# A change to a kernel

A Trainium2 kernel in raw Bass. Each change is traced through the code before it is run; then its result is given, and at the end why.

## The inputs

From the reference program:

~~~python
kernel_name = 'mk_decoder_postln_d1_seqx_r4_98a34b'
~~~

The reference program's inputs, by name, type and shape:

~~~text
x: float32 [4, 512, 256]
ctx_1024: float32 [4, 512, 256]
L0_attn_w_in: float32 [128, 256]
L0_attn_w_out: float32 [256, 128]
L0_attn_w_gate: float32 [256, 256]
L0_attn_b_gate: float32 [256]
L0_attn_log_decay: float32 [64]
L0_attn_frequency: float32 [64]
L0_attn_coupling: float32 [4, 16, 16]
L0_attn_w_mlp1: float32 [1024, 256]
L0_attn_b_mlp1: float32 [1024]
L0_attn_w_mlp2: float32 [256, 1024]
L0_attn_b_mlp2: float32 [256]
L0_attn_ln1_g: float32 [256]
L0_attn_ln1_b: float32 [256]
L0_attn_ln2_g: float32 [256]
L0_attn_ln2_b: float32 [256]
L0_xattn_wq_w: float32 [256, 256]
L0_xattn_wq_b: float32 [256]
L0_xattn_wk_w: float32 [256, 256]
L0_xattn_wk_b: float32 [256]
L0_xattn_wv_w: float32 [256, 256]
L0_xattn_wv_b: float32 [256]
L0_xattn_wo_w: float32 [256, 256]
L0_xattn_wo_b: float32 [256]
L0_ffn_Wr: float32 [48, 256]
L0_ffn_W1: float32 [48, 4, 256, 256]
L0_ffn_b1: float32 [48, 4, 256]
L0_ffn_W2: float32 [48, 4, 256, 64]
L0_ffn_b2: float32 [48, 4, 64]
~~~

## The kernel

This version passes the check below. Parts that the changes do not touch are left out, as marked.

~~~python
from contextlib import ExitStack
import numpy as np
import concourse.bass as bass
from concourse import mybir
F32 = mybir.dt.float32
BF16 = mybir.dt.bfloat16
U32 = mybir.dt.uint32
I32 = mybir.dt.int32
ALU = mybir.AluOpType
ACT = mybir.ActivationFunctionType
AX = mybir.AxisListType
P = 128
B, T, D = 4, 512, 256
TT = T // P
KT = D // P
NK = 64
C = 64
NCH = T // C
CH, CK = 4, 16
MLP = 1024
MT = MLP // P
NH, HD = 16, 16
GH = 4
NG = NH // GH
NPC = 3
NPR = 6
SK = NPR * HD
SX = SK + GH * NPC
K_PIECES = (0, 1, 2, 0, 1, 0)
Q_PIECES = (0, 0, 0, 1, 1, 2)
NRD = len(K_PIECES) + len(Q_PIECES)
VW = 32
E, S = 48, 4
M2 = 256
KO = D // S
CAP = int(1.5 * B * T / E)
NP = E // 2
RING = 6
APART = 18
KEPT = 2
SUMS_IN = [(0, 1), (2, 7), (3, 4), (5, 6)]
W1C = 2 * KT * S * M2
W2C = 2 * S * (M2 // P) * KO
ARENA = 21120
EPS = 1e-5
# ... lines 46 to 49 left out
LAST_IN_BANK = [max(n + 1 for n in range(NG * NSH) if n % 3 == u) for u in range(3)]
# ... lines 51 to 53 left out
MID = 2
def _cut(tiles, cuts):
    banks = [(i, n, heads) for i in tiles
             for n, heads in enumerate(SHARED_Q[i], sum(len(q) for q in SHARED_Q[:i]))]
    return banks[:cuts[0]], banks[cuts[0]:cuts[1]], banks[cuts[1]:]
SCORED = [_cut(tiles, cuts) for tiles, cuts in zip(TILES_OF, CUTS)]
TASKS = {
    (0, 0): ([("query_in", 0, 1), ("query_in", 1, 1)], [], [], []),
    (0, 2): ([], [("bias", 0, 0)], [], []),
    (0, 3): ([], [("query", 0, 1)], [("query", 1, 1)], [("heads", 1, -1)]),
    (1, 0): ([("key", 0, 1)], [], [], []),
    (1, 1): ([("output", 0, -1)], [("split_q", 0, 1)], [("key", 1, 1)], []),
    (1, 3): ([], [], [("output", 1, -1), ("split_k", 0, 1)], [("stats", 0, -1)]),
    (2, 0): ([("value", 0, 1)], [], [], []),
# ... lines 68 to 74 stand in the diff
HIDDEN = (4, 5, 0, 1)
TWO_PI_HI = 6.28125
TWO_PI_LO = 2 * np.pi - 6.28125
ROUND = 12582912.0
V_G1, V_B1, V_G2, V_B2, V_BM, V_DEC, V_FRQ, V_K, V_Q = 0, 2, 4, 6, 8, 16, 17, 18, 20
VCOLS = 22
R_GATE, R_M2, R_V, R_O = (256 * n for n in range(4))
RCOLS = 4 * 256
class Signal:
    def __init__(self, sem, per, unit=1):
        self.s, self.per, self.unit = sem, per, unit
    def now(self, b, k):
        return (b * self.per + (self.per + k)) * self.unit
    def before(self, b, k):
        return (b * self.per + k) * self.unit
def build(nc, x, ctx_in, w_in, w_gate, w_out, coupling, w_mlp1, w_mlp2, w_q, w_kv, w_o, w_r,
          vecs, rows, b1, b2, experts, out):
    x2_rows = nc.dram_tensor("x2_rows", (B * T, D), F32, kind="Internal").ap()
    sums = nc.dram_tensor("sums", (4 * B * T, D), F32, kind="Internal").ap()
    b2_rows = nc.dram_tensor("b2_rows", (NP, NPC, 2, D), BF16, kind="Internal").ap()
    pieces = nc.dram_tensor("pieces", (2, NPC, KT, P, T), BF16, kind="Internal").ap()
    stack = ExitStack()
    with stack:
        def sb(name, shape, dt=F32):
            return stack.enter_context(nc.sbuf_tensor(name, shape, dt))
        def sem(name):
            return stack.enter_context(nc.semaphore(name))
        def signal(name, per, unit=1):
            return Signal(sem(name), per, unit)
        PS = stack.enter_context(nc.psum_tensor("PS", [P, 8 * 512], F32))
        def bank(n, k=1):
            return PS[:, n * 512:(n + k) * 512]
        X = sb("X", [P, B * TT, D])
        Y = sb("Y", [P, B * TT, D])
        A = sb("arena", [P, ARENA])
        ring_a = sb("ring_a", [P, 3, W1C + W2C])
        ident = sb("ident", [P, P])
        identb = sb("identb", [P, P], BF16)
        cos_t = sb("cos_t", [P, C])
        sin_t = sb("sin_t", [P, C])
        sin_u = sb("sin_u", [P, C])
        vec = sb("vec", [P, VCOLS])
        row = sb("row", [P, 6 * D])
        wq_s = sb("wq_s", [P, KT, D])
        wkv_s = sb("wkv_s", [P, KT, 2 * D])
        wo_s = sb("wo_s", [P, KT, D])
        wr_s = sb("wr_s", [P, KT, 64])
        stats = sb("stats", [P, TT, 6])
        mv = sb("mv", [P, TT, 2])
        ve = sb("ve", [P, TT])
        rstd = sb("rstd", [P, TT])
        mhalf = sb("mhalf", [P, TT])
        causal = sb("causal", [P, P], BF16)
        Mx = sb("Mx", [P, 2, TT, GH])
        Mr = sb("Mr", [P, TT, GH])
        nst = sb("nst", [P, 2, TT, GH, NPC], BF16)
        own = sb("own", [P, GH])
        zrow = sb("zrow", [P, D])
        rden = sb("rden", [P, TT, GH])
        used = [0]
        def carve(n):
            a = used[0]
            used[0] += n
            assert used[0] <= ARENA, used
            return A[:, a:a + n]
        wm1_s = carve(KT * MLP).rearrange("p (k n) -> p k n", k=KT)
        wm2_s = carve(MT * D).rearrange("p (k n) -> p k n", k=MT)
        xT2 = carve(KT * T).rearrange("p (k n) -> p k n", k=KT)
        xn = carve(TT * D).rearrange("p (t n) -> p t n", t=TT)
        wi_s = carve(KT * P).rearrange("p (k n) -> p k n", k=KT)
        wg_s = carve(KT * D).rearrange("p (k n) -> p k n", k=KT)
        wc_s = carve(D)
        wout_s = carve(D)
# ... lines 148 to 166 left out
        QTs = carve(NH * T // 2).bitcast(BF16).rearrange("p (h n) -> p h n", h=NH)
        pbs = carve(2 * GH * T)
        pb = [pbs[:, n * GH * T:(n + 1) * GH * T].rearrange("p (h n) -> p h n", h=GH)
# ... lines 170 to 175 left out
        kp = carve(NPC * KT * T // 2).bitcast(BF16).rearrange("p (c k n) -> p c k n", c=NPC, k=KT)
# ... lines 177 to 179 left out
        qp = over[:, 0:NPC * KT * T // 2].bitcast(BF16)\
            .rearrange("p (c k n) -> p c k n", c=NPC, k=KT)
        qr = over[:, NPC * KT * T // 2:NPC * KT * T // 2 + KT * T]\
# ... lines 183 to 189 left out
        assert NPC * KT * T // 2 + KT * T <= W1C
# ... lines 191 to 221 left out
        pair_of = yr[0:2 * NPC, 2432:2496].bitcast(BF16)
# ... lines 223 to 225 left out
        b2_s = [x_flat[0:2 * NPC, 2048 + n * D:2048 + n * D + D // 2].bitcast(BF16)
                for n in range(RING)]
        b2_f = over[0:E, W1C:W1C + D]
        b2_p = over[0:E, W1C + D:W1C + D + NPC * D // 2].bitcast(BF16)\
            .rearrange("p (c n) -> p c n", c=NPC)
        flat = [m[:, :, :].rearrange("p k n -> p (k n)") for m in (wkv_s, wq_s, wo_s)] + [row]
        free = [(m, a) for m in flat for a in range(0, m.shape[1], D)]
        def reuse():
            m, a = free.pop(0)
# ... lines 235 to 283 left out
        kpr = signal("kpr", KT)
        qpr = signal("qpr", KT)
        ksa = signal("ksa", KT + 1)
        ksd = signal("ksd", KT + 1)
        qsa = signal("qsa", KT + 1)
        qsd = signal("qsd", KT + 1)
        k_out = signal("k_out", 1, 16)
        q_out = signal("q_out", 1, 16)
        kq_in = [signal(f"kq_in{g}", NRD, 16) for g in range(NG)]
        ones = sem("ones")
        owns = sem("owns")
        vpr = signal("vpr", 2)
        vev = signal("vev", 2)
        smm = signal("smm", NG * NSH)
# ... lines 298 to 304 stand in the diff
        pvs = signal("pvs", NG * TT)
        oev = signal("oev", NG)
        otp = signal("otp", NG)
        odv = signal("odv", NG * 2)
        o2t = signal("o2t", KT)
        o2e = signal("o2e", KT)
        omm = signal("omm", 2)
        ln4 = signal("ln4", 2 + 3 * TT)
        rs4 = signal("rs4", 2)
        x2t = signal("x2t", KT)
        x2e = signal("x2e", KT)
        lgm = signal("lgm", 1)
        lge = signal("lge", 1)
        x2o = signal("x2o", 2, 16)
# ... lines 319 to 347 left out
        three = sem("three")
        fjoin = sem("fjoin")
        flast = sem("flast")
        fnorm = sem("fnorm")
        fstat = sem("fstat")
        fvar = sem("fvar")
        froot = sem("froot")
        fout = sem("fout")
        stored = sem("stored")
        vset = sem("vset")
        pool_held = sem("pool_held")
        dve_held = sem("dve_held")
        offs = sem("offs")
        b2_in = sem("b2_in")
        b2_split = sem("b2_split")
        b2_out = sem("b2_out")
        VALUES, CHOSEN, SHIFTED, ROWS, WEIGHED, TOPK = 22, 31, 33, 34, 39, 40
        CONSTS, SETUP, ANGLES = 11, 10, 9
        def final_sum(b, t):
            at = bank(SUMS_IN[b][t // 2])
            return at[:, (t % 2) * D:(t % 2 + 1) * D]
            return bank(b - 1, 2).rearrange("p (t d) -> p t d", d=D)
        def logit_rows(b):
            return slice(64, P) if isinstance(b, int) and b >= 2 else slice(0, 64)
        def chain(p):
            return (p % 2, p // 2) if p < APART else (0, p - APART // 2)
        x_v = x.rearrange("b (t p) d -> b p t d", p=P)
        ctx_v = ctx_in.rearrange("b (k p) t -> b p k t", p=P)
        pieces_v = [pieces[n].rearrange("c k p t -> p c k t") for n in range(2)]
        out_v = out.rearrange("b (t p) d -> p (b t) d", p=P)
        x2_v = x2_rows.rearrange("(p b t) d -> b p t d", p=P, b=B)
        sums_v = sums.rearrange("(a p b t) d -> a b p t d", p=P, b=B, a=4)
        sums_all = sums.rearrange("(a p n) d -> a p n d", p=P, a=4)
        def wide(ap, n):
            return ap.unsqueeze(1).to_broadcast([ap.shape[0], n, ap.shape[1]])
        spare_banks = [5, 7]
        score_banks, exp_banks = (0, 1, 2), (3, 4)
        def spare(k):
            return bank(spare_banks[k % 2])
        def slots(b, do, first=False, last=False):
            for g in range(NG):
                prev = (b, g - 1) if g > 0 else None if first else (b - 1, NG - 1)
                then = (b, g + 1) if g + 1 < NG else None if last else (b + 1, 0)
# ... lines 391 to 398 left out
        late = [(name, 0, k) for *_, name, k, ahead in IN_TIME if name == "value" and ahead > 0]
        finish = [(name, B - 1, k) for *_, name, k, ahead in IN_TIME if ahead < 0]
        halves = (slice(0, NK), slice(NK, P)), (slice(NK, P), slice(0, NK))
        block = stack.enter_context(nc.Block())
        @block.sync
        def _(sp):
# ... lines 405 to 415 left out
            sp.dma_start(row[:, R_M2:RCOLS], rows[:, R_M2:].to_broadcast([P, RCOLS - R_M2]))\
# ... lines 417 to 435 left out
            sp.wait_ge(consts, CONSTS)
            for a in range(1, 4):
                sp.dma_start(sums_all[a], wide(zrow[:], B * TT)).then_inc(zsum, 16)
# ... lines 439 to 453 left out
            def key_out(b):
                sp.wait_ge(ksd.s, ksd.now(b, KT + 1))
                sp.dma_start(pieces_v[0], kp).then_inc(k_out.s, 16)
            def query_out(b):
                sp.wait_ge(qsd.s, qsd.now(b, KT + 1))
                sp.dma_start(pieces_v[1], qp).then_inc(q_out.s, 16)
            def pieces_in(b, g, n, dst, runs, landed):
                heads = slice(GH * g, GH * g + GH)
                at = GH * (g % 2)
                if g == 0:
                    sp.wait_ge(landed.s, landed.now(b, 1))
                for r, c in enumerate(runs):
                    part = pieces[n, c, g // 2].rearrange("(d h) t -> d h t", d=HD)[:, at:at + GH, :]\
                        .rearrange("d h t -> d (h t)")
                    sp.dma_start(dst[HD * r:HD * r + HD, heads, :].rearrange("p h t -> p (h t)"),
# ... lines 469 to 472 left out
            def queries_in(b, g):
                sp.wait_ge(stm.s, stm.before(b, (g + 1) * NSH))
                pieces_in(b, g, 1, QTs, Q_PIECES, q_out)
            def outputs(b):
                sp.wait_ge(ln4.s, ln4.now(b, 2 + 3 * TT))
# ... lines 478 to 483 left out
            sp.wait_ge(b2_split, 2 * NPC - 1)
            for c in range(NPC):
# ... lines 486 to 489 left out
            sp.wait_ge(b2_out, 16 * NPC)
# ... lines 491 to 546 left out
            for b in range(B):
                tiles = slice(b * TT, (b + 1) * TT)
# ... lines 549 to 565 left out
        @block.gpsimd
        def _(pool):
            for g in (rs1, res, rs2, rs3):
                pool.sem_inc(g.s, g.per)
            pool.sem_inc(yrot.s, yrot.per + 1)
            step = [0]
            def const(ins):
                step[0] += 1
                ins.then_inc(consts, 1)
            def settle():
                pool.wait_ge(consts, step[0])
            const(pool.memset(ident[:], 0.0))
            const(pool.memset(identb[:], 0.0))
            const(pool.memset(causal[:], 0.0))
            const(pool.memset(mhalf[:], -0.5))
            const(pool.memset(zrow[:], 0.0))
            const(pool.memset(decay, 1.0))
            const(pool.iota(ph_i, pattern=[[1, C]], base=0, channel_multiplier=0))
            settle()
            for m in (ident, identb):
                const(pool.affine_select(out=m[:], in_=m[:], compare_op=ALU.not_equal, fill=1.0,
                                         base=0, pattern=[[-1, P]], channel_multiplier=1))
            const(pool.affine_select(out=causal[:], in_=causal[:],
                                     compare_op=ALU.is_ge, fill=NEG, base=0,
                                     pattern=[[-1, P]], channel_multiplier=1))
            settle()
            const(pool.memset(decay.rearrange("p (n c) -> p n c", c=C)[:, :, C - 1:C], 0.0))
            def root(norm, rs, b, k):
                pool.wait_ge(norm.s, norm.now(b, k))
                pool.sem_inc(pool_held, 1)
                pool.tensor_scalar(ve[:], mv[:, :, 1], EPS, None, ALU.add).then_inc(rs.s, 1)
                pool.wait_ge(rs.s, rs.now(b, 1))
                pool.tensor_tensor(rstd[:], ve[:], mhalf[:], ALU.pow).then_inc(rs.s, 1)
            def rotated(b):
# ... lines 600 to 602 left out
                pool.tensor_tensor(yc.rearrange("p (n c) -> p n c", c=C), y3,
                                   wide(cos_t[:], NCH), ALU.mult).then_inc(yrot.s, 1)
            def ahead(b):
# ... lines 606 to 612 left out
                pool.tensor_tensor(xb, xb, wide(row[:, R_M2:R_M2 + D], TT), ALU.add)\
# ... lines 614 to 630 left out
            for c in range(NPC):
                pool.tensor_copy(b2_p[:, c, :], b2_f).then_inc(b2_split, 1)
                pool.wait_ge(b2_split, 2 * c + 1)
                if c + 1 < NPC:
                    pool.tensor_tensor(b2_f, b2_f, b2_p[:, c, :], ALU.subtract)\
# ... lines 636 to 644 left out
            for g in range(NG):
                if g == 2:
                    pool.wait_ge(m2.s, m2.now(B - 1, 1))
                pool.tensor_copy(KTs[SK:SX, GH * g:GH * g + GH, :],
                                 own[SK:SX, :].unsqueeze(2).to_broadcast([SX - SK, GH, T]))\
                    .then_inc(ones, 1)
            pool.wait_ge(ones, NG)
# ... lines 652 to 655 left out
            def with_bias(b):
# ... lines 657 to 659 left out
                pool.tensor_tensor(xb, xb, wide(row[:, R_O:R_O + D], TT), ALU.add)\
                    .then_inc(xob.s, 1)
            def pool_slot(b, g, j, prev, then, *steps):
                pool.wait_ge(exq.s, exq.now(b, g * NSH + FIRST[j] + len(SHARED[j])))
                pool.sem_inc(pool_held, 1)
                pool.affine_select(out=pb[j % 2][:, :, 0:P], in_=pb[j % 2][:, :, 0:P],
                                   compare_op=ALU.is_ge, fill=0.0, base=0,
                                   pattern=[[0, GH], [1, P]], channel_multiplier=-1)\
                    .then_inc(msk.s, 1)
                for name, c, k in steps[0] + steps[1] + steps[2] + steps[3]:
                    if name == "bias":
                        with_bias(c)
                    elif name == "stats":
                        root(ln4, rs4, c, 2 + 2 * TT)
# ... lines 674 to 677 left out
            root(ln4, rs4, B - 1, 2 + 2 * TT)
# ... lines 679 to 684 left out
            for c in range(NPC):
# ... lines 686 to 689 left out
            lo = slice(0, 64)
# ... lines 691 to 732 left out
            for b in range(2):
                tiles = slice(b * TT, (b + 1) * TT)
# ... lines 735 to 739 left out
            for b in range(B - 1):
                tiles = slice(b * TT, (b + 1) * TT)
# ... lines 742 to 748 left out
                pool.tensor_tensor(fshift[:, tiles], fmv[:, tiles, 0], frstd[:, tiles], ALU.mult)\
                    .then_inc(froot, 1)
                pool.wait_ge(froot, 4 * b + 3)
                pool.tensor_scalar(fshift[:, tiles], fshift[:, tiles], -1.0, None, ALU.mult)\
                    .then_inc(froot, 1)
            last = slice((B - 1) * TT, B * TT)
# ... lines 755 to 758 left out
            pool.tensor_tensor(fshift[:, last], fshift[:, last], frstd[:, last], ALU.mult)\
                .then_inc(froot, 1)
        @block.vector
        def _(dve):
# ... lines 763 to 778 left out
            def norm(sig, rs, src, dst, first, b, before=None):
                tile = lambda t: src[:, first + t, :]
                dve.wait_ge(rs.s, rs.now(b, 2))
                if before is not None:
                    dve.wait_ge(*before)
                for t in range(TT):
                    dve.tensor_scalar(dst(t), tile(t),
                                      mv[:, t, 0:1], rstd[:, t:t + 1],
                                      ALU.subtract, ALU.mult).then_inc(sig.s, 1)
# ... lines 788 to 797 left out
            dve.wait_ge(consts, CONSTS)
            dve.wait_ge(w_vec, 16)
            link(dve.tensor_copy(ph, ph_i))
            link(dve.tensor_scalar(ph, ph, vec[:, V_FRQ:V_FRQ + 1], None, ALU.mult))
            turns, angle = rot2[:, 0:2 * C], rot2[:, 2 * C:4 * C]
            sine, cosine = slice(0, C), slice(C, 2 * C)
            for at, turn in (sine, 0.0), (cosine, 0.25):
                link(dve.tensor_scalar(turns[:, at], ph, float(1 / (2 * np.pi)), turn, ALU.mult,
                                       ALU.add))
            link(dve.tensor_scalar(turns, turns, ROUND, ROUND, ALU.add, ALU.subtract))
            norm(ln1, rs1, X, lambda t: xn1[:, t, :], 0, 0, (xt1.s, xt1.before(0, 1)))
            by_turn = lambda m: m.rearrange("p (n c) -> p n c", c=C)
            link(dve.scalar_tensor_tensor(by_turn(angle), by_turn(turns), -TWO_PI_HI, wide(ph, 2),
                                          ALU.mult, ALU.add))
            link(dve.scalar_tensor_tensor(angle, turns, -TWO_PI_LO, angle, ALU.mult, ALU.add))
# ... lines 813 to 815 left out
            assert step[0] == ANGLES, step
            dve.wait_ge(trig, 1)
            link(dve.tensor_scalar(decay, decay, mag, None, ALU.mult))
            assert step[0] == SETUP, step
            def rotate(b):
                ps0 = bank(2).rearrange("p (n c) -> p n c", c=C)
                dve.wait_ge(beta.s, beta.now(b, 1))
                dve.tensor_tensor(rot.rearrange("p (n c) -> p n c", c=C), ps0,
                                  wide(cos_t[:], NCH), ALU.mult).then_inc(rots.s, 1)
                for to, at in halves:
                    dve.tensor_tensor(rot2.rearrange("p (n c) -> p n c", c=C)[to], ps0[at],
                                      wide(sin_u[at, :], NCH), ALU.mult).then_inc(rots.s, 1)
# ... lines 828 to 831 left out
                dve.tensor_tensor_scan(ysc[:, ::-1], decay[:, ::-1], rot[:, ::-1], 0.0,
                                       ALU.mult, ALU.add).then_inc(rots.s, 1)
# ... lines 834 to 837 left out
            def crossed(b):
                dve.wait_ge(rots.s, rots.now(b, 6))
                y3, ys3 = (m.rearrange("p (n c) -> p n c", c=C) for m in (ysc, ys))
                for to, at in halves:
                    dve.tensor_tensor(ys3[to], y3[at], wide(sin_t[at, :], NCH), ALU.mult)\
                        .then_inc(yrot.s, 1)
            def both_parts(b):
                dve.wait_ge(rots.s, rots.now(b, 6))
                y3, yc3, ys3 = (m.rearrange("p (n c) -> p n c", c=C) for m in (ysc, yc, ys))
                dve.tensor_tensor(yc3, y3, wide(cos_t[:], NCH), ALU.mult).then_inc(yrot.s, 1)
                dve.wait_ge(trig, 7)
                for to, at in halves:
                    dve.tensor_tensor(ys3[to], y3[at], wide(sin_t[at, :], NCH), ALU.mult)\
# ... lines 851 to 854 left out
            def gate_in(b):
# ... lines 856 to 858 left out
                dve.tensor_tensor(gz, bank(6, 2).rearrange("p (t n) -> p t n", t=TT),
                                  wide(row[:, R_GATE:R_GATE + D], TT), ALU.add)\
                    .then_inc(gpre.s, 1)
            def gate_out(b):
                dve.wait_ge(gact.s, gact.now(b, 1))
                dve.wait_ge(hmm.s, hmm.now(b, 1))
                dve.tensor_tensor(hg, bank(2, 2).rearrange("p (t n) -> p t n", t=TT), gz,
                                  ALU.mult).then_inc(hgs.s, 1)
# ... lines 867 to 893 left out
                ln_mid(b)
            ln_in_statistics(1)
            dve.wait_ge(trig, 5)
            rotate(0)
            both_parts(0)
            gate_in(0)
            ln_in_norm(1)
            gate_out(0)
            residual(0)
            ln_mid(0)
            with dve.Fori(0, B - 2) as b:
                recurrence(b + 1)
                ln_out(b)
                ln_out_norm(b)
# ... lines 908 to 914 stand in the diff
                              .rearrange("p (h c) -> p h c", h=GH), AX.X, ALU.add)\
                .then_inc(owns, 1)
            dve.wait_ge(res.s, res.now(B - 1, 1))
            def rest(read, done, parts, left, bias):
                def step(b, m):
                    dve.wait_ge(read.s, read.now(b, m + 1))
                    dve.wait_ge(done.s, done.before(b, KT + 1))
                    dve.scalar_tensor_tensor(left[:, m, :], spare(m), vec[:, bias + m:bias + m + 1],
                                             parts[:, 0, m, :], ALU.add, ALU.subtract)\
                        .then_inc(done.s, 1)
                return step
            def last_piece(read, done, parts, left):
                def step(b, k):
                    dve.wait_ge(read.s, read.now(b, KT + 1))
                    dve.wait_ge(done.s, done.now(b, KT))
                    dve.tensor_tensor(parts[:, 2], left, parts[:, 1], ALU.subtract)\
                        .then_inc(done.s, 1)
                return step
            def dve_value(b, m):
# ... lines 934 to 937 left out
                for t in range(TT):
                    ins = dve.tensor_tensor(Vb[:, t, 8 * m:8 * m + 8, 0:HD],
                                            spare(m)[:, t * P:(t + 1) * P]
                                            .rearrange("p (h d) -> p h d", d=HD), bias, ALU.add)
                ins.then_inc(vev.s, 1)
            def maxima(group, banks):
                for i, u, heads in banks:
                    b, g = group
                    w = (i + 1) * P
                    if u == 0:
                        dve.wait_ge(mneg.s, mneg.now(b, 4 * (g - 1)) if g >= 2
                                    else mneg.before(b, 4 * (NG + g - 1)))
                    dve.wait_ge(smm.s, smm.now(b, g * NSH + u + 1))
                    dve.tensor_reduce(Mx[:, g % 2, i, heads[0]:heads[-1] + 1],
                                      bank(score_banks[(g * NSH + u) % 3])[:, 0:len(heads) * w]
                                      .rearrange("p (h n) -> p h n", h=len(heads)),
                                      AX.X, ALU.max).then_inc(mxs.s, 1)
            def negate(b, g):
                m, d = Mx[:, g % 2], nst[:, g % 2]
                dve.wait_ge(mxs.s, mxs.now(b, NSH * (g + 1)))
                dve.wait_ge(ntp.s, ntp.now(b, g - 1) if g >= 2 else ntp.before(b, NG + g - 1))
                dve.tensor_scalar(d[:, :, :, 0], m, -1.0, None, ALU.mult).then_inc(mneg.s, 1)
                dve.wait_ge(mneg.s, mneg.now(b, 4 * g + 1))
                dve.scalar_tensor_tensor(Mr[:], m, -1.0, d[:, :, :, 0], ALU.mult, ALU.subtract)\
                    .then_inc(mneg.s, 1)
                dve.scalar_tensor_tensor(d[:, :, :, 1], m, -1.0, d[:, :, :, 0], ALU.mult,
                                         ALU.subtract).then_inc(mneg.s, 1)
# ... lines 965 to 970 stand in the diff
                if g == 0:
                    dve.wait_ge(o2t.s, o2t.before(b, KT))
                dve.reciprocal(rden[:], o[:, :, :, HD]).then_inc(odv.s, 1)
                dve.wait_ge(odv.s, odv.now(b, 2 * g + 1))
                dve.tensor_tensor(
                    otok[:, :, g * GH * HD:(g + 1) * GH * HD]
                    .rearrange("p t (h v) -> p t h v", h=GH), o[:, :, :, 0:HD],
                    rden[:].unsqueeze(3).to_broadcast([P, TT, GH, HD]), ALU.mult)\
                    .then_inc(odv.s, 1)
            def dve_output(b, m):
                dve.wait_ge(omm.s, omm.now(b, m + 1))
                dve.wait_ge(xob.s, xob.now(b, 1))
                dve.wait_ge(x2o.s, x2o.before(b, 2))
                dve.wait_ge(x2t.s, x2t.before(b, KT))
                dve.tensor_tensor(x2b[:, 2 * m:2 * m + 2, :],
                                  spare(m).rearrange("p (t n) -> p t n", t=2),
                                  X[:, bass.ds(b * TT + 2 * m, 2), :], ALU.add).then_inc(ln4.s, 1)
            def dve_stats(b, k):
                dve.wait_ge(ln4.s, ln4.now(b, 2))
                statistics(ln4, x2b, 0, b, 2)
            def dve_norm(b, k):
                norm(ln4, rs4, x2b, lambda t: x2b[:, t, :], 0, b)
            dve_steps = {"key": rest(ksa, ksd, kp, kr, V_K), "query": rest(qsa, qsd, qp, qr, V_Q),
                         "value": dve_value, "split_k": last_piece(ksa, ksd, kp, kr),
                         "split_q": last_piece(qsa, qsd, qp, qr), "output": dve_output,
                         "stats": dve_stats, "norm": dve_norm}
            def dve_do(steps):
                for name, c, k in steps:
                    if name in dve_steps:
                        dve_steps[name](c, k)
            def dve_slot(b, g, j, prev, then, *steps):
                shares = SCORED[j] if then is not None else ([], [], [])
                of = len(SHARED[j])
                half = len(shares[0]) * min(MID, of) // of
                maxima(then, shares[0][:half])
                dve_do(steps[0])
                maxima(then, shares[0][half:])
                if j == 0 and prev is not None:
# ... lines 1009 to 1014 stand in the diff
                    negate(*then)
                dve_do(steps[3])
            spare_banks[:] = 2, 3
            dve_do(early + middle + late)
            ln_out(B - 1)
            spare_banks[:] = 5, 7
            for share in SCORED:
# ... lines 1022 to 1027 stand in the diff
                slots(b, dve_slot)
            slots(B - 1, dve_slot, last=True)
            divide(B - 1, NG - 1)
            for m in range(2):
                dve.wait_ge(omm.s, omm.now(B - 1, m + 1))
                if m == 0:
                    dve.wait_ge(xob.s, xob.now(B - 1, 1))
                    dve.wait_ge(x2o.s, x2o.before(B - 1, 2))
                    dve.wait_ge(x2t.s, x2t.before(B - 1, KT))
                pair = slice(2 * m, 2 * m + 2)
                dve.tensor_tensor(x2b[:, pair, :], bank(m).rearrange("p (t n) -> p t n", t=2),
                                  X[:, (B - 1) * TT + 2 * m:(B - 1) * TT + 2 * m + 2, :], ALU.add)\
                    .then_inc(ln4.s, 1)
                dve.wait_ge(ln4.s, ln4.now(B - 1, 3 * m + 1))
                for t in range(2 * m, 2 * m + 2):
                    dve.bn_stats(stats[:, t, :], x2b[:, t, :]).then_inc(ln4.s, 1)
            dve.wait_ge(ln4.s, ln4.now(B - 1, 2 + TT))
            for t in range(TT):
                dve.bn_aggr(mv[:, t, :], stats[:, t, :]).then_inc(ln4.s, 1)
            dve_norm(B - 1, 0)
            dve.wait_ge(x2t.s, x2t.now(B - 1, KT))
            dve.tensor_copy(x2T[:, 1, :], spare(1)).then_inc(x2e.s, 1)
# ... lines 1050 to 1063 left out
            lo = slice(0, 64)
            tile_of = far_v
            then(dve.tensor_scalar(tile_of, top_i, float(1 / P), 0.5 / P - 0.5, ALU.mult, ALU.add))
            then(dve.tensor_scalar(tile_of, tile_of, ROUND, ROUND, ALU.add, ALU.subtract))
            then(dve.scalar_tensor_tensor(top_f, tile_of, 1.0 / (B * TT) - P, top_i, ALU.mult,
                                          ALU.add))
            then(dve.tensor_scalar(far_i[lo, :], top_f[64:P, ::-1], 0.5, None, ALU.add))
            then(dve.tensor_tensor(sel_i[lo, :], top_f[lo, :], far_i[lo, :], ALU.subtract))
            dve.wait_ge(far_in, 1)
            then(dve.tensor_tensor(pick[lo, :], top_v[lo, :], near_v[lo, :], ALU.is_ge))
            then(dve.tensor_tensor(sel_i[lo, :], sel_i[lo, :], pick[lo, :], ALU.mult))
# ... lines 1075 to 1077 left out
            then(dve.tensor_scalar(smx[lo, 1:2], top_v[lo, 0:1], near_v[lo, CAP - 1:CAP], -1.0,
                                   ALU.max, ALU.mult))
# ... lines 1080 to 1082 left out
            then(dve.tensor_scalar(icol, rows_at, float(B * TT), None, ALU.mult))
            assert steps[0] == ROWS, steps
            dve.wait_ge(offs, 4)
            then(dve.tensor_scalar(jcf, rows_at, float(B * TT), off, ALU.mult, ALU.add))
# ... lines 1087 to 1091 left out
            then(dve.tensor_scalar(sel_v[lo, :], sel_v[lo, :], smx[lo, 3:4], None, ALU.mult))
# ... lines 1093 to 1101 left out
            def hidden_bias(p):
                for a in range(2):
# ... lines 1104 to 1106 left out
                    dve.tensor_tensor(
# ... lines 1108 to 1110 left out
                        .rearrange("p e c a -> p (e c a)").unsqueeze(2).to_broadcast([P, 8, CAP]),
                        ALU.add).then_inc(hbs.s, 1)
            def weigh(p, u, free):
                dve.wait_ge(y2m.s, y2m.now(p, 1))
                if free is not None:
                    dve.wait_ge(*free)
                dve.tensor_scalar(ye[u % RING], bank(5 + u % 2)[:, 0:D], wcol[:, bass.ds(p, 1)],
                                  None, ALU.mult).then_inc(yws.s, 1)
            def choose(p):
# ... lines 1120 to 1122 left out
                for h, first in enumerate((off, far_off)):
                    half = slice(h * B * TT // 2, (h + 1) * B * TT // 2)
# ... lines 1125 to 1154 left out
            def four(b):
                tiles = slice(b * TT, (b + 1) * TT)
# ... lines 1157 to 1182 left out
            last = slice((B - 1) * TT, B * TT)
            dve.wait_ge(fvar, B * TT)
            dve.tensor_scalar(fve[:, last], fmv[:, last, 1], EPS, None, ALU.add).then_inc(flast, 1)
            dve.tensor_scalar(fshift[:, last], fmv[:, last, 0], -1.0, None, ALU.mult)\
                .then_inc(flast, 1)
            dve.wait_ge(froot, 4 * (B - 1) + 1)
            for t in range(B * TT - 2, B * TT):
                dve.tensor_scalar(X[:, t, :], final_sum(B - 1, t % TT), fmv[:, t, 0:1],
                                  frstd[:, t:t + 1], ALU.subtract, ALU.mult).then_inc(fnorm, 1)
        @block.scalar
        def _(act):
# ... lines 1194 to 1198 left out
            act.dma_start(row[:, R_GATE:R_GATE + D],
                          rows[:, R_GATE:R_GATE + D].to_broadcast([P, D])).then_inc(w_gate_s, 16)
# ... lines 1201 to 1225 left out
            act.wait_ge(setup, ANGLES)
            act.activation(cos_t[:], ys[:, C:2 * C], ACT.Sin).then_inc(trig, 1)
            upper, lower = slice(0, NK), slice(NK, P)
# ... lines 1229 to 1233 left out
            act.activation(wc_s, bank(0)[:, 0:D], ACT.Copy).then_inc(wc_mm, 1)
# ... lines 1235 to 1247 left out
            for g in (xte, ksa, qsa, nte, exq, oev, o2e, x2e, lge):
                act.sem_inc(g.s, g.per)
            act.wait_ge(res.s, res.now(B - 1, 1))
            def plain(written, read, dst):
                def step(b, k):
                    act.wait_ge(written.s, written.now(b, k + 1))
                    act.activation(dst[:, k, :], spare(k), ACT.Copy).then_inc(read.s, 1)
                return step
            def first_piece(made, read, sent, parts, bias):
                def step(b, m):
                    act.wait_ge(made.s, made.now(b, m + 1))
                    act.wait_ge(sent.s, sent.before(b, 1))
                    act.activation(parts[:, 0, m, :], spare(m), ACT.Identity,
                                   bias=vec[:, bias + m:bias + m + 1]).then_inc(read.s, 1)
                return step
            def middle_piece(done, read, parts, left):
                def step(b, k):
                    act.wait_ge(done.s, done.now(b, KT))
                    act.activation(parts[:, 1], left, ACT.Copy).then_inc(read.s, 1)
                return step
            def act_logits(b, k):
                act.wait_ge(lgm.s, lgm.now(b, 1))
                at = b % 2 if isinstance(b, int) else b
                act.activation(LG2[logit_rows(b), bass.ts(at, T)], spare(0)[logit_rows(b), :],
# ... lines 1272 to 1281 stand in the diff
                for n, heads in enumerate(SHARED[j], FIRST[j]):
                    if n == FIRST[j]:
                        act.wait_ge(pvs.s, pvs.now(b, t - 1) if t >= 2
                                    else pvs.before(b, NG * TT + t - 1))
                    act.wait_ge(stm.s, stm.now(b, g * NSH + n + 1))
                    act.activation(
                        pb[j % 2][:, heads[0]:heads[-1] + 1, 0:w],
                        bank(exp_banks[(g * NSH + n) % 2])[:, 0:len(heads) * w]
                        .rearrange("p (h n) -> p h n", h=len(heads)),
                        ACT.Exp, scale=float(HD) ** -0.5).then_inc(exq.s, 1)
                    yield n - FIRST[j] + 1
            def group_out(b, g):
                act.wait_ge(otp.s, otp.now(b, g) if g > 0 else otp.before(b, NG))
                act.wait_ge(pvs.s, pvs.now(b, TT * (g + 1)))
                act.activation(oTs, bank(6), ACT.Copy).then_inc(oev.s, 1)
            act_steps = {"query_in": plain(xtp, xte, aT),
                         "key": first_piece(kpr, ksa, k_out, kp, V_K),
                         "query": first_piece(qpr, qsa, q_out, qp, V_Q),
                         "split_k": middle_piece(ksd, ksa, kp, kr),
                         "split_q": middle_piece(qsd, qsa, qp, qr),
                         "heads": plain(o2t, o2e, oT2), "turn": plain(x2t, x2e, x2T),
# ... lines 1303 to 1307 left out
            def act_slot(b, g, j, prev, then, *steps):
                if j == 0 and prev is not None:
# ... lines 1310 to 1314 left out
                if j == TT - 1 and then is not None:
# ... lines 1316 to 1330 left out
            group_out(B - 1, NG - 1)
            act_do([("heads", B - 1, 1), ("turn", B - 1, 0), ("logits", B - 1, 0)])
# ... lines 1333 to 1337 left out
            def tokens(p):
                act.wait_ge(xgt.s, xgt.now(p, 1))
                act.wait_ge(h1m.s, h1m.before(p, 2))
                act.activation(xgT.rearrange("p k n -> p (k n)"), bank(0)[:, 0:KT * P], ACT.Copy)\
                    .then_inc(xge.s, 1)
            def first_half(p):
                act.wait_ge(h1m.s, h1m.now(p, 1))
                act.wait_ge(htm.s, htm.before(p, 1))
                act.activation(HB[:, 0:512], bank(1), ACT.Copy).then_inc(hea.s, 1)
# ... lines 1347 to 1384 left out
        def _(pe):
            for g in (xt1, beta, hmm, xt2, m1, m2):
                pe.sem_inc(g.s, g.per)
            def run_idle(n, at):
                for _ in range(n):
                    pe.matmul(bank(at), identb[:], wide(ident[:].bitcast(BF16), 2), start=True,
# ... lines 1391 to 1403 left out
            def project(b, free=None):
# ... lines 1405 to 1410 left out
                if free is not None:
# ... lines 1412 to 1450 left out
            pe.wait_ge(consts, CONSTS)
# ... lines 1452 to 1468 left out
                expand(b, range(MT))
                mix(b + 1)
                pe.wait_ge(gpre.s, gpre.now(b + 1, 1))
                shrink(b, range(TT))
                turn_1(b + 2)
                turn_2(b + 1)
                project(b + 2, ln3.now(b, 1))
            expand(B - 2, range(MT))
            mix(B - 1)
            pe.wait_ge(gpre.s, gpre.now(B - 1, 1))
            shrink(B - 2, range(TT))
            turn_2(B - 1)
            for g in (xtp, kpr, qpr, vpr, smm, ntp, stm, pvs, otp, o2t, omm, x2t, lgm):
# ... lines 1482 to 1490 stand in the diff
                for t in range(TT):
                    mm = pe.transpose(o[:, t * P:(t + 1) * P], src[:, t, k * P:(k + 1) * P],
                                      ident[:])
                return mm
            def pe_query_in(b, k):
                if k == 0:
                    pe.wait_ge(xs_in.s, xs_in.now(b, 1))
                turned(take(k, xte, xte.now(b, k + 1)), xs, k).then_inc(xtp.s, 1)
            def projected(o, xt, w, m):
                for t in range(2):
                    for k in range(KT):
                        mm = pe.matmul(o[:, t * D:(t + 1) * D],
                                       xt[:, k, (2 * m + t) * P:(2 * m + t + 1) * P], w[:, k, :],
# ... lines 1504 to 1509 left out
            def pe_key(b, m):
                pe.wait_ge(c_in[b % 2].s, c_in[b % 2].now(b // 2, 1))
                pe_features(take(m, ksd, ksd.now(b, m + 1)), wkv_s[:, :, m * P:(m + 1) * P], cTs[b % 2])\
                    .then_inc(kpr.s, 1)
            def pe_query(b, m):
                pe.wait_ge(xte.s, xte.now(b, KT))
                pe_features(take(m, qsd, qsd.now(b, m + 1)), wq_s[:, :, m * P:(m + 1) * P], aT)\
                    .then_inc(qpr.s, 1)
            def pe_value(b, m):
                pe.wait_ge(c_in[b % 2].s, c_in[b % 2].now(b // 2, 1))
                o = take(m, vev, vev.now(b, m + 1))
# ... lines 1521 to 1526 left out
            def scores(group, banks):
                for i, u, heads in banks:
# ... lines 1529 to 1531 left out
                        pe.wait_ge(kq_in[g].s, kq_in[g].now(b, NRD))
                    if u >= 3 or g > 0:
                        pe.wait_ge(mxs.s, mxs.now(b, NSH * g + u - 2))
                    else:
                        pe.wait_ge(mxs.s, mxs.before(b, LAST_IN_BANK[u]))
                    o = bank(score_banks[(g * NSH + u) % 3])
                    pe.matmul(o[:, 0:len(heads) * w].rearrange("p (h n) -> p h n", h=len(heads))
                              [:, :, i * P:w], identb[:], wide(causal[:], len(heads)),
                              start=True, stop=False, skip_group_check=True)
                    for a, h in enumerate(heads):
                        mm = pe.matmul(o[:, a * w:(a + 1) * w],
                                       QTs[0:SK, g * GH + h, i * P:(i + 1) * P],
                                       KTs[0:SK, g * GH + h, 0:w], start=False, stop=True,
                                       skip_group_check=True)
# ... lines 1546 to 1552 stand in the diff
                mm.then_inc(ntp.s, 1)
# ... lines 1554 to 1561 stand in the diff
                        pe.wait_ge(exq.s, exq.before(b, NG * NSH + n - 1))
                    for a, h in enumerate(heads):
                        mm = pe.matmul(bank(exp_banks[(g * NSH + n) % 2])[:, a * w:(a + 1) * w],
                                       KTs[0:SX, g * GH + h, j * P:(j + 1) * P],
                                       QTs[0:SX, g * GH + h, j * P:T], start=True, stop=True)
                    mm.then_inc(stm.s, 1)
                    yield
            def values(b, g, j):
                pe.wait_ge(msk.s, msk.now(b, g * TT + j + 1))
                if j == 0:
                    pe.wait_ge(oev.s, oev.now(b, g) if g > 0 else oev.before(b, NG))
                    if g % 2 == 0:
                        pe.wait_ge(vev.s, vev.now(b, g // 2 + 1))
                for h in range(GH):
                    mm = pe.matmul(bank(6)[VW * h:VW * (h + 1), j * P:T], Vb[:, j, g * GH + h, :],
# ... lines 1577 to 1579 left out
            def heads_out(b, g):
                pe.wait_ge(oev.s, oev.now(b, g + 1))
                o = take(1, odv, odv.now(b, 2 * g + 2))
# ... lines 1583 to 1585 left out
            def pe_heads(b, k):
                pe.wait_ge(odv.s, odv.now(b, NG * (k + 1)))
                turned(take(k, o2e, o2e.now(b, k + 1)), otok, k).then_inc(o2t.s, 1)
            def pe_output(b, m):
                pe.wait_ge(o2e.s, o2e.now(b, KT))
                projected(take(m, ln4, ln4.now(b, m + 1)), oT2, wo_s, m).then_inc(omm.s, 1)
            def pe_turn(b, k):
                pe.wait_ge(ln4.s, ln4.now(b, 2 + 3 * TT))
                turned(take(k, x2e, x2e.now(b, k + 1)), x2b, k).then_inc(x2t.s, 1)
            def pe_logits(b, k):
                pe.wait_ge(x2e.s, x2e.now(b, KT))
                o = take(0, lge, lge.now(b, 1))
# ... lines 1598 to 1601 left out
            pe_steps = {"query_in": pe_query_in, "key": pe_key,
                        "query": pe_query, "value": pe_value, "heads": pe_heads,
# ... lines 1604 to 1608 left out
            def output_half(k):
                pe.wait_ge(o2e.s, o2e.now(B - 1, k + 1))
                if k == 0:
                    pe.wait_ge(mxs.s, mxs.now(B - 1, NSH * NG))
# ... lines 1613 to 1620 left out
            def pe_slot(b, g, j, prev, then, *steps):
                shares = SCORED[j] if then is not None else ([], [], [])
# ... lines 1623 to 1628 left out
                if j == 0 and prev is not None:
# ... lines 1630 to 1633 left out
                if j == TT - 1 and then is not None:
# ... lines 1635 to 1641 left out
                if then is None and j == TT - 2:
# ... lines 1643 to 1664 left out
            pe.wait_ge(ones, NG)
# ... lines 1666 to 1670 left out
            heads_out(B - 1, NG - 1)
# ... lines 1672 to 1676 left out
            o = [take(k, x2e, x2e.now(B - 1, KT)) for k in range(KT)]
            for t in range(TT):
                pe.wait_ge(ln4.s, ln4.now(B - 1, 2 + 2 * TT + t + 1))
# ... lines 1680 to 1691 left out
            for a in range(2):
                half = slice(32 * a, 32 * a + 32)
# ... lines 1694 to 1698 left out
            for a in range(2):
                half = slice(32 * a, 32 * a + 32)
# ... lines 1701 to 1757 left out
            def join_part(b, n, part):
                rows_of = slice(b * TT + 2 * n, b * TT + 2 * n + 2)
                return pe.matmul(bank(SUMS_IN[b][n]), ident[:],
                                 part[:, rows_of, :].rearrange("p t d -> p (t d)"),
                                 start=False, stop=(part is X), skip_group_check=True)
            pe.wait_ge(offs, 3 + NPC)
# ... lines 1764 to 1808 left out
def kernel(**inputs):
# ... lines 1810 to 1816 left out
    by_part = lambda m: m.reshape(KT, 2 * GH, HD, -1).swapaxes(1, 2).reshape(m.shape)
# ... lines 1818 to 1825 left out
    arrays = {
# ... lines 1827 to 1840 left out
        "rows": np.concatenate([w("attn_b_gate"), w("attn_b_mlp2"),
# ... lines 1842 to 1853 left out
~~~

## The check

Each version is built for the chip and then run in the instruction-level simulator with its race detector on. The run must end, and the outputs must be finite and agree with the reference within bounds. A version can fail by a data race, a semaphore race, a deadlock, NaN or inf, wrong values, a read of memory that it has not written, or a refusal by the build. The simulator fills memory that was never written with NaN and refuses most reads of bytes that still belong to an earlier tile.

## Change 1, to the kernel above

~~~diff
--- before.py
+++ after.py
@@ -68,7 +68,7 @@
     (2, 1): ([], [("norm", 0, -1)], [], [("heads", 0, 0)]),
     (2, 3): ([], [("turn", 0, -1), ("turn", 1, -1)], [], []),
     (3, 0): ([("logits", 0, -1)], [], [], []),
-    (3, 3): ([("value", 1, 1)], [], [], []),
+    (3, 3): ([], [], [("value", 1, 1)], []),
 }
 IN_TIME = sorted((g + NG * -ahead, j, n, m, name, k, ahead) for (g, j), lists in TASKS.items()
                  for n, names in enumerate(lists) for m, (name, k, ahead) in enumerate(names))
@@ -298,7 +298,8 @@
         mxs = signal("mxs", NG * NSH)
         mneg = signal("mneg", NG * 4)
         ntp = signal("ntp", NG)
-        nte = signal("nte", NG * 2)
+        nte = signal("nte", NG)
+        nted = signal("nted", NG * 2)
         stm = signal("stm", NG * NSH)
         exq = signal("exq", NG * NSH)
         msk = signal("msk", NG * TT)
@@ -908,7 +909,7 @@
             recurrence(B - 1, then=False)
             ln_out(B - 2)
             ln_out_norm(B - 2)
-            for g in (vev, ksd, qsd, mxs, mneg, odv, ln4):
+            for g in (vev, ksd, qsd, mxs, mneg, nted, odv, ln4):
                 dve.sem_inc(g.s, g.per)
             dve.wait_ge(rows_in, 16)
             dve.tensor_reduce(own[SK:SX, :], ident[SK:SX, SK:SX]
@@ -965,6 +966,13 @@
                 dve.wait_ge(mneg.s, mneg.now(b, 4 * g + 3))
                 dve.tensor_tensor(d[:, :, :, 2], Mr[:], d[:, :, :, 1], ALU.subtract)\
                     .then_inc(mneg.s, 1)
+            def dve_minus_max(b, g):
+                rows = slice(SK, SX)
+                dve.wait_ge(ntp.s, ntp.now(b, g + 1))
+                negated = spare(0).bitcast(BF16)[rows, 0:T]
+                dve.tensor_copy(QTs[rows, GH * g + 1, :], negated).then_inc(nted.s, 1)
+                dve.tensor_copy(QTs[rows, GH * g + 2:GH * g + 4, :], wide(negated, 2))\
+                    .then_inc(nted.s, 1)
             def divide(b, g):
                 o = spare(1).rearrange("p (t h v) -> p t h v", t=TT, h=GH)
                 dve.wait_ge(otp.s, otp.now(b, g + 1))
@@ -1009,6 +1017,8 @@
                     divide(*prev)
                 dve_do(steps[1])
                 maxima(then, shares[1])
+                if j == TT - 1 and then is not None:
+                    dve_minus_max(*then)
                 dve_do(steps[2])
                 maxima(then, shares[2])
                 if j == 2 and then is not None:
@@ -1022,6 +1032,7 @@
                 for banks in share:
                     maxima((0, 0), banks)
             negate(0, 0)
+            dve_minus_max(0, 0)
             ln_out_norm(B - 1)
             slots(0, dve_slot, first=True)
             for b in range(1, B - 1):
@@ -1272,10 +1283,8 @@
                                ACT.Copy).then_inc(lge.s, 1)
             def minus_max(b, g):
                 act.wait_ge(ntp.s, ntp.now(b, g + 1))
-                for m in range(2):
-                    act.activation(QTs[SK:SX, GH * g + 2 * m:GH * g + 2 * m + 2, :],
-                                   wide(spare(0).bitcast(BF16)[SK:SX, 0:T], 2), ACT.Copy)\
-                        .then_inc(nte.s, 1)
+                act.activation(QTs[SK:SX, GH * g, :], spare(0).bitcast(BF16)[SK:SX, 0:T], ACT.Copy)\
+                    .then_inc(nte.s, 1)
             def exponentials(b, g, j):
                 w = T - j * P
                 t = g * TT + j
@@ -1482,9 +1491,12 @@
                 pe.sem_inc(g.s, g.per)
             pe.wait_ge(w_att, 16 * 4)
             read_by = {0: None, 1: None}
+            negated_by_dve = []
             def take(k, sig, value):
                 if read_by[k % 2] is not None:
                     pe.wait_ge(*read_by[k % 2])
+                if k % 2 == 0 and negated_by_dve:
+                    pe.wait_ge(nted.s, negated_by_dve.pop())
                 read_by[k % 2] = (sig.s, value)
                 return spare(k)
             def turned(o, src, k):
@@ -1546,7 +1558,8 @@
                     mm.then_inc(smm.s, 1)
             def minus_max(b, g):
                 pe.wait_ge(mneg.s, mneg.now(b, 4 * (g + 1)))
-                o = take(0, nte, nte.now(b, 2 * g + 2)).bitcast(BF16)
+                o = take(0, nte, nte.now(b, g + 1)).bitcast(BF16)
+                negated_by_dve.append(nted.now(b, 2 * g + 2))
                 for i in range(TT):
                     mm = pe.transpose(o[SK:SX, i * P:(i + 1) * P],
                                       nst[:, g % 2, i].rearrange("p h c -> p (h c)"), identb[:])
@@ -1554,8 +1567,10 @@
             def shifted(b, g, j):
                 w = T - j * P
                 for n, heads in enumerate(SHARED[j], FIRST[j]):
-                    if j == 0 and heads[0] % 2 == 0:
-                        pe.wait_ge(nte.s, nte.now(b, 2 * g + heads[0] // 2 + 1))
+                    if j == 0 and heads[0] == 0:
+                        pe.wait_ge(nte.s, nte.now(b, g + 1))
+                    elif j == 0 and heads[0] < 3:
+                        pe.wait_ge(nted.s, nted.now(b, 2 * g + heads[0]))
                     if n >= 2 or g > 0:
                         pe.wait_ge(exq.s, exq.now(b, g * NSH + n - 1))
                     else:
~~~

### Trace

1. Hunks in order.
   - TASKS (3,3): value 1 moves from list 0 to list 2.
   - Signals: `nte` per-count falls from 8 to 4; `nted` is new with 8.
   - DVE setup: `nted` joins the `sem_inc` list.
   - New `dve_minus_max`: reads `spare(0)` on partitions 96:108 and writes QTs heads 1, 2, 3 of a group.
   - `dve_slot` at j = 3 and the preamble call it.
   - ACT `minus_max` keeps head 0 only.
   - PE `take` gains a second wait on even banks; PE `minus_max` queues its value.
   - PE `shifted` splits its j = 0 waits between `nte` and `nted`.

2. TASKS move. Value 1 uses `take(1)`, the odd spare. Its result is needed by `vev.now(b, g // 2 + 1)` at g = 2 of the next batch. Work listed at (3,3) with ahead = 1 still precedes that by two groups. On DVE it now follows `dve_minus_max` in the slot. PE does not wait for its own value result before the transposes in any printed line. No count changes.

3. `nte` counts. `act.sem_inc(g.s, g.per)` gives 4, then one increment per group. `now(0, 1)` = 0 + 4 + 1 = 5, met by group 0. For b = 1, g = 2, `now(1, 3)` = 4 + 4 + 3 = 11; increments are 4 + 4 + 3 = 11. For b = 3, g = 3: 12 + 4 + 4 = 20 against 4 + 16. All agree.

4. `nted` counts. DVE starts it at 8 and adds two per group. Group 0 of batch 0: head 1 waits for 9, head 2 for 10, the transpose bank's reuse for 10. For b = 1, g = 2, `now(1, 6)` = 8 + 8 + 6 = 22, and increments are 8 + 8 + 6 = 22. For b = 3, g = 3, the total is 24 + 8 + 8 = 40 against 8 + 32. A single engine makes every increment, so no other increment can meet these waits.

5. Does each matmul of `shifted` wait for its rows? At j = 0, w is 512, so one fp32 head fills a bank and heads come singly. Head 0 waits on `nte`; head 1 on `nted` 2g+1, the copy to `GH * g + 1`; head 2 on 2g+2, the copy to heads 2 and 3. Head 3 needs no further wait, since that last copy covers it. Later j reuse rows already awaited by PE.

6. Can DVE overwrite QTs rows still being read? `dve.wait_ge(ntp.s, ntp.now(b, g + 1))` follows PE transposes issued after the previous batch's matmuls on this group. The Trainium skill's TensorE page states that matmuls start and complete in program order, so the `ntp` increment implies that those reads ended. ACT writes head 0 and the DMA writes rows 0:96, both disjoint from DVE's bytes.

7. Operands. DVE reads bf16 from PSUM at partition 96 and writes SBUF, one tensor input, all legal. The second copy's shapes are [12, 2, 512] on both sides through `wide(negated, 2)`. `spare_banks[:] = 5, 7` stands before the first call, so `spare(0)` is bank 5.

8. Bank reuse by PE. `take(0, nte, ...)` stores ACT's value, and the append stores DVE's. The next even `take` waits for both and pops. Batches are unrolled by `for b in range(1, B - 1)`, so the list is followed in emission order. An odd `take` touches bank 7 only. PE writes after both readers.

9. Does DVE's new blocking wait close a cycle? At j = 2 DVE runs `negate(*then)`; at j = 3 it does list 1, then waits for `ntp`. PE's transposes need `mneg`, already raised, and the last even reader. At (0,3) that reader may be query 0, from list 1, whose DVE step precedes the new wait. A danger would exist if PE ran its transposes before query 0's `take(0)`: PE would wait for `nted` and DVE for `qpr`. The body of `pe_slot` is left out around this point, though its `if j == TT - 1` follows the `heads_out` branch as on DVE. No printed line shows a cycle.

10. Preamble: `negate(0, 0)`, then `dve_minus_max(0, 0)`, then `ln_out_norm(B - 1)`. The norm moves behind PE's first transposes. No printed wait of PE before those transposes names that norm's result; the full preamble is left out.

11. Are ACT's and DVE's reads of bank 5 ordered with each other? ACT does `act.wait_ge(ntp.s, ntp.now(b, g + 1))` and reads `spare(0).bitcast(BF16)[SK:SX, 0:T]`. DVE does `dve.wait_ge(ntp.s, ntp.now(b, g + 1))` and reads the same partitions and bytes. Both are released by one increment. DVE does not wait on `nte`, and ACT's printed code does not wait on `nted`.

12. Is a pair of reads harmless? In SBUF it would be. The Trainium skill's PSUM page states that two engines on one bank and one 32-partition quadrant collide, ScalarE read with VectorE read included, with wrong data and no arbitration. Both read bank 5, partitions 96 to 107, in quadrant 3. The older pair on a spare bank, `first_piece` and `rest`, is serialized: DVE waits for `read.now(b, m + 1)`, ACT's increment. The removed form had ACT alone read the transposed maxima.

13. Does scheduling keep them apart by chance? In the preamble DVE has just finished `negate` and reaches its wait while PE transposes; ACT's place is partly left out. DVE reads 512 columns twice, the second copy broadcast to 1024 outputs, so the window is long. Sixteen groups repeat the pair, and the printed synchronization does not separate them.

14. Weighing. The counts, the QTs hazards and PE's reuse of bank 5 close. The unordered ACT and DVE reads of bank 5 remain, first met at group 0 of batch 0. Whether the detector counts two reads as a bank conflict is the remaining uncertainty; otherwise a pass would follow, the deadlock question of step 9 being only weakly open. The forecast is a PSUM bank conflict.

Verdict before the run: it fails with a data race (chance of passing: 40 in 100).

### Result

The version failed with a data race.

~~~text
PsumBankConflict: PSUM bank conflict (core 0): Activation READ(PS) and the earlier DVE READ(PS) both use PSUM bank 5, partitions 96-127, and nothing orders them: the earlier instruction is DVE instruction #226 and engine Activation is only synchronized with DVE instructions through #224.
Prior Instruction I-1947 : DVE TensorCopy out=[dt.bfloat16@arena_set+4064256:[[42240, 12], [1, 1024]]] in=[dt.bfloat16@PS_set+791552:[[8192, 12], [0, 2], [1, 512]]]  update:S[nted]++1
Current Instruction I-3513 : ACT Activation wait:S[ntp]>=5 out=[dt.bfloat16@arena_set+4063232:[[42240, 12], [1, 512]]] in=[dt.bfloat16@PS_set+791552:[[8192, 12], [1, 512]], 0, 1, 0] func=ActivationFunctionType.Copy  update:S[nte]++1
~~~

## Trying a fix

Steps 11 and 12 found this. The message's `S[ntp]>=5` is `ntp.now(0, 1)`, ACT's head 0 copy; DVE's two-head broadcast is the earlier reader of bank 5. ACT's `minus_max` must also wait for DVE's second `nted`; DVE then never waits for ACT's copy.

~~~diff
--- before.py
+++ after.py
@@ -1284,4 +1284,5 @@
             def minus_max(b, g):
                 act.wait_ge(ntp.s, ntp.now(b, g + 1))
+                act.wait_ge(nted.s, nted.now(b, 2 * g + 2))
                 act.activation(QTs[SK:SX, GH * g, :], spare(0).bitcast(BF16)[SK:SX, 0:T], ACT.Copy)\
                     .then_inc(nte.s, 1)
~~~

The wait asks for 10 at group 0, reached after both DVE copies, so every pair of bank 5 reads is ordered. The next even `take` still waits for both engines. Between `negate` and the copies DVE has only query 0 of (0,3), whose even bank already ties it to PE's transposes, so no new cycle should arise. The left-out slot bodies, and faults that the early stop hid, remain the risk. Chance of passing: 82 in 100.

The patched version passed the check.

The run confirms that the added wait orders the two reads and closes no cycle in the simulator; the patched version was not run on a chip. It cures the fault and gives up the overlap of ACT's head 0 copy with DVE's copies. "DVE then never waits for ACT's copy" holds only for DVE's two copies of the same group: PE's next even `take` waits for `nte` before it writes bank 5 again.

## Why change 1 failed

The deciding rule is on the Trainium skill's PSUM page: two engines on one bank and 32-partition quadrant collide, a ScalarE read with a VectorE read included. A chip could be harmed too, where the two reads overlap in time: the page reports an error and mostly wrong data for colliding reads. In the kernel before the change ACT alone read these maxima, so no second reader had to be ordered.

The trace in hindsight. Steps 11 and 12 decided it. Step 13 is false in "reads 512 columns twice": the second copy's input pattern `[0, 2], [1, 512]` passes them twice more, so the two copies read 512 + 1024 = 1536 elements per partition. The other counts recompute, among them 5, 11 and 20 for `nte` and 22 and 40 for `nted`. Step 8 leaned on a loop printed for DVE; PE's own loop is left out. Step 9 names the wrong semaphore in "DVE for `qpr`": `rest(qsa, qsd, qp, qr, V_Q)` makes DVE wait for `qsa`, which ACT raises after its own wait on `qpr`; the cycle it describes would run through ACT. Steps 9 and 10 rested on left-out lines of `pe_slot` and the preamble. The message settles the doubt of step 14: the checker counts two reads as a conflict. The patched version keeps DVE's wait on `ntp` and PE's queued `nted` value, and it passes, so the cycle of step 9 did not arise there in the simulator.

To carry over. When two of TensorE, ScalarE and VectorE access PSUM, as when an evacuation is split between ScalarE and VectorE, check that their accesses, reads against reads included, are ordered or lie in different banks or 32-partition quadrants; one shared producer semaphore orders neither reader with the other.
